# A change to a kernel

A Trainium2 kernel in raw Bass. Each change is traced through the code before it is run; then its result is given, and at the end why.

## The kernel

This version passes the check below. Parts that the changes do not touch are left out, as marked.

~~~python
import numpy as np
import concourse.bass as bass
from concourse import mybir
from contextlib import ExitStack
F32 = mybir.dt.float32
F32R = mybir.dt.float32r
I32 = mybir.dt.int32
ALU = mybir.AluOpType
ACT = mybir.ActivationFunctionType
AX = mybir.AxisListType
D = 192
DA = 128
# ... lines 13 to 35 left out
class Attention:
    def __init__(self, dram, kind, H, d, G, qk, qcol, vcol, C, dve_steps, scale=1.0, bias=None, vb=None, ob=None,
                 no=2, R=96, NC=2, low_rank=False, mix=False):
        self.dram, self.kind, self.H, self.d, self.G = dram, kind, H, d, G
        self.qk, self.qcol, self.vcol, self.C, self.dve_steps = qk, qcol, vcol, C, dve_steps
        self.scale, self.bias, self.vb, self.ob, self.no = scale, bias, vb, ob, no
        self.no_q = 4 if kind in ("performer", "causal") else NC
        self.R, self.NC, self.HCH, self.low_rank, self.mix = R, NC, H // NC, low_rank, mix
# ... lines 44 to 54 left out
SHAPE_COLS = Columns([("ident", 128), ("head16", 6), ("parity", 2), ("head32", 3), ("head64", 2), ("cos", SLOT), ("sin", SLOT),
                      ("causal", SLOT), ("halfnorm", D), ("rowcol", 10), ("outside", 1), ("order8", 8), ("fold", 64)])
# ... lines 57 to 68 left out
def vit_tower(nc, a, out, stop=99):
# ... lines 70 to 76 left out
    with ctx:
# ... lines 78 to 172 left out
        psum = ctx.enter_context(nc.psum_tensor("psum", [128, 8 * 512], F32))
        bank = [psum[:, 512 * j:512 * j + 512] for j in range(8)]
# ... lines 175 to 184 left out
        mix = {n: ctx.enter_context(nc.semaphore("mix_" + n)) for n in
               ("early", "factors", "logits", "scores", "s_out", "s_in", "s_all", "ranked", "m_out", "m_all", "shares",
                "pooled", "raised", "added", "kept", "mixed", "step")}
# ... lines 188 to 310 left out
                    nc.scalar.activation(dst[:, t, :], src[:, t, :], ACT.Identity, bias=rstd[:, 3, t:t + 1],
                                         scale=rstd[:, 2, t:t + 1])
            phases.append(beside(dict(vector=vector, scalar=scalar), *others))
        def statistics(dve, x, t, ready, count):
            dve.wait_ge(ready, count)
            nc.vector.bn_stats(stats[:, t, :], x[:, t, :]).then_inc(tile["stats"], 1)
        def mean_of(dve, t, before):
            dve.wait_ge(tile["stats"], before + t + 1)
            nc.vector.bn_aggr(mv[:, t, :], stats[:, t, :]).then_inc(tile["mean"], 1)
        def claim(name):
            made[name] += TILES
            return made[name] - TILES
        def keep_clock(o, n):
            for _ in range(n):
                nc.tensor.matmul(o[:, 0:CLOCK], shp[:, SHAPE_COLS["ident"]], shp[:, 0:CLOCK], start=True, stop=True)
        def transpose_b(o, x):
            ident = shp[:, SHAPE_COLS["ident"]]
            nc.tensor.transpose(o, x[:, DB:D], ident)
            return nc.tensor.transpose(o[0:DB, :], x[:, DA:D], ident)
        TBLK = [(0, 2), (2, 4), (6, 4), (10, 3)]
        TURNED = [(0, 4), (4, 4), (8, 4), (12, 1)]
        AHEAD_OF = dict(attention=[(0, 0), (6, 7), (4, 5), (2, 3)], experts=[(1, 1), (4, 5), (6, 7), (2, 3)])
        x_from = {}
        def packed_end(c):
            return min(TOK, SLOT * -(-max(c - 2, 0) // (SLOT - 1)))
        def x_made(eng, at, cols):
            group = [128 * (t0 + n) >= cols for t0, n in TBLK].index(True)
            eng.wait_ge(s["lo_full"].sem, at + group + 1)
        def features_phase(src, *others, ln=None, norm_of=None, plain=False, keep=None, gate=None, clear=False, ahead_of="attention", packed=False):
            on_dve = (1, 2)
            on_act = [i for i in range(4) if i not in on_dve]
            b = base(t_full=4, t_used=1 + len(on_dve), dve_step=1 if keep is not None else 0,
                     root=2 if keep is not None else 1, normed=len(on_act), hi_full=4, scale_full=1, lo_full=4,
                     hi_step=4 if ln else 0)
            means = made["means"]
            if gate:
                g_col, g_n = gate
                gate_raw = dat[:, DATA_COLS[g_col]].rearrange("p (k e) -> p k e", k=2)
                gate_at = gates_so_far[0]
                gates_so_far[0] += 2
            pieces = [p for o in others for p in o.get("high", ())]
            late_weights = any(o.get("late") for o in others)
            ident = shp[:, SHAPE_COLS["ident"]]
            def runs(i):
                t0, n = TBLK[i]
                a, e = 128 * t0, 128 * (t0 + n)
                if not packed:
                    return [(slice(a, e), lambda p: p)]
                first, last, w = -(-a // SLOT), e // SLOT, SLOT - 1
                out = []
                def run(image, slot, end):
                    x = 2 + w * image + slot - 1
                    m = SLOT * image + slot - a
                    out.append((slice(x, x + end - slot), lambda p: p[:, m:m + end - slot]))
                if a == 0:
                    out.append((slice(0, 2), lambda p: p[:, 0:1].to_broadcast([p.shape[0], 2])))
                if a % SLOT:
                    run(a // SLOT, max(a % SLOT, 1), SLOT)
                out.append((slice(2 + w * first, 2 + w * last),
                            lambda p: p[:, SLOT * first - a:SLOT * last - a].rearrange("p (m s) -> p m s", s=SLOT)[:, :, 1:SLOT]))
                if e % SLOT > 1:
                    run(last, 1, e % SLOT)
                return out
            def like(x, p):
                return x.rearrange("p (m s) -> p m s", s=SLOT - 1) if len(p.shape) == 3 else x
            def banks(i, n):
                first, second = AHEAD_OF[ahead_of][i]
# ... lines 378 to 383 stand in the diff
                    elif norm_of is not None:
                        pe.wait_ge(s["normed"].sem, b["normed"] + on_act.index(i) + 1)
                    pa, pbk = banks(i, n)
                    for j in range(n):
                        y = src[:, t0 + j, :]
                        nc.tensor.transpose(pa[:, 128 * j:128 * j + 128], y[:, 0:DA], ident)
                        ins = transpose_b(pbk[:, 128 * j:128 * j + 128], y)
                    ins.then_inc(s["t_full"].sem, 1)
                if norm_of is not None and not gate:
                    pe.wait_ge(s["hi_full"].sem, b["hi_full"] + 1)
                    if not plain:
                        pe.wait_ge(s["lo_full"].sem, b["lo_full"] + 1)
                    keep_clock(bank[AHEAD_OF[ahead_of][0][0]], 2)
            def scalar(act):
                def root():
                    act.wait_ge(tile["mean"], means)
                    nested = keep is not None
                    nc.scalar.activation(rstd[:, 1, :], mv[:, :, 1], ACT.Sqrt,
                                         bias=eps[:, 1:2] if nested else eps[:, 0:1],
                                         scale=1.0 + LN_EPS if nested else 1.0).then_inc(s["root"].sem, 1)
                def normalise(i):
                    t0, n = TBLK[i]
                    act.wait_ge(s["scale_full"].sem, b["scale_full"] + 1)
                    for t in range(t0, t0 + n):
                        ins = nc.scalar.activation(src[:, t, :], norm_of[:, t, :], ACT.Identity,
                                                   bias=rstd[:, 3, t:t + 1], scale=rstd[:, 2, t:t + 1])
                    ins.then_inc(s["normed"].sem, 1)
                def high(i):
                    t0, n = TBLK[i]
                    act.wait_ge(s["t_full"].sem, b["t_full"] + i + 1)
                    for part in range(2):
                        src_p = banks(i, n)[part]
                        c = slice(128 * t0, 128 * (t0 + n))
                        for o in ((feat[:, part, c], xb[:, c])[:part + 1] if ln else (x_f[:, part, c],) if plain else ((xa_hi, xb)[part][:, c],)):
                            if ln:
                                g = DATA_COLS.lo(ln) + part
                                ins = nc.scalar.activation(o, src_p, ACT.Identity, bias=dat[:, g + 2:g + 3],
                                                           scale=dat[:, g:g + 1])
                            elif packed:
                                for x, of in runs(i):
                                    p = of(src_p)
                                    ins = nc.scalar.activation(like((xa_hi, xb)[part][:, x], p), p, ACT.Identity)
                            else:
                                ins = nc.scalar.activation(o, src_p, ACT.Identity)
                    ins.then_inc(s["hi_full"].sem, 1)
                if norm_of is not None:
                    def piece(*which):
                        for p in which:
                            if p < len(pieces):
                                pieces[p](act)
                    preload(ACT.Sqrt)
                    if gate:
                        nc.scalar.activation(gw[:, :, 0:g_n], gate_raw, ACT.Identity).then_inc(gate_w, 1)
                    root()
                    normalise(on_act[0])
                    if keep is not None:
                        nc.scalar.activation(once[:, 1, :], mv[:, :, 1], ACT.Sqrt, bias=eps[:, 0:1])\
                            .then_inc(s["root"].sem, 1)
                    late = norm_of is None or late_weights
                    if not late:
                        piece(0)
                    for i in on_act[1:]:
                        normalise(i)
                    if not late:
                        piece(1)
                    high(0)
# ... lines 450 to 458 left out
            def vector(dve):
                def normalise(i):
                    t0, n = TBLK[i]
                    for t in range(t0, t0 + n):
                        ins = nc.vector.tensor_scalar(src[:, t, :], norm_of[:, t, :], mv[:, t, 0:1],
# ... lines 464 to 471 left out
                if norm_of is not None:
# ... lines 473 to 476 left out
                    dve.wait_ge(s["hi_full"].sem, b["hi_full"] + i + 1)
# ... lines 478 to 492 left out
            def inner(dve, part):
# ... lines 494 to 497 left out
                for t in range(9) if part == 0 else range(9, TILES):
                    nc.vector.tensor_scalar(keep[:, t, :], norm_of[:, t, :], mv[:, t, 0:1], once[:, 2, t:t + 1],
                                            ALU.subtract, ALU.mult)
            def gpsimd(pool):
# ... lines 502 to 505 left out
                if norm_of is not None:
# ... lines 507 to 509 left out
            if norm_of is None:
# ... lines 511 to 528 left out
        def gates(E, g_col, gb_col, kind, plain=False, packed=False):
            steps = {"softmax": 6, "top1": 10, "top2": 22}[kind]
# ... lines 531 to 584 left out
            def vector(dve):
# ... lines 586 to 604 left out
                if kind != "top2":
# ... lines 606 to 610 left out
                    if kind == "softmax":
# ... lines 612 to 640 left out
        def expert_weights(E, dram, after, spread=False, turned=False):
# ... lines 642 to 920 left out
        def experts_phase(E, dram, b1_col, b2_col, res, func, weights, gating=None, onto=None, stats_of=None):
# ... lines 922 to 925 left out
            updated = claim("updated") if onto is not None else None
            before = claim("means") if stats_of is not None else None
# ... lines 928 to 1038 left out
            def vector(dve):
                if low_of_first is not None:
# ... lines 1041 to 1065 left out
                def total(t):
                    done = s["y_used"].sem, b["y_used"] + TILES * E + t + 1
                    if onto is not None:
# ... lines 1069 to 1072 left out
                    if stats_of is not None:
                        statistics(dve, stats_of, t, *done)
                def gather(e, j, k):
                    last = isinstance(e, int) and e == E - 1
                    t0, nt = BLOCKS[k]
                    for t in range(t0, t0 + nt):
# ... lines 1079 to 1090 left out
                        if last and t and stats_of is not None:
                            mean_of(dve, t - 1, before)
                    if last and t == TILES - 1:
                        total(t)
                        if stats_of is not None:
# ... lines 1096 to 1102 left out
                        gather(e, j, k - 1)
                    gather(e, j, 3)
                over_experts(dve, body, 1 if E > 2 else 0)
            phases.append(dict(tensor=tensor, scalar=scalar, vector=vector, gpsimd=gpsimd, sync=sync))
        def route_tables():
            def sync(sp):
                sp.dma_start(rp[:, :], a["route_tables"]).then_inc(route["tables"], 16)
                sp.dma_start(x_ext[:, :, D:ROW], a["numbers"]).then_inc(route["tables"], 16)
            return dict(sync=sync)
        def routed_phase(pack, b2_col, res, gating, next_load):
            E, N = 8, PLACES
            updated, means_before = claim("updated"), claim("means")
            tri, ones, = rp[:, 0:128], rp[:, 128:256]
            upto = rp[:, 256:360].rearrange("p (e k) -> p e k", e=E)
            before = rp[:, 360:424].rearrange("p (e f) -> p e f", e=E)
            places = rp[0:1, 424:424 + E * N].rearrange("p (b e) -> p b e", e=E)
            chosen = gsc[:, 2, 0:TILES * E]
            c3 = chosen.rearrange("p (t e) -> p t e", e=E)
            inv = sml[:, 32:32 + TILES]
            rows_d, back_d = route_rows, route_back
            def sync(sp):
                sp.wait_ge(route["places"], 1)
                def of_expert(p):
                    e = sp.value_load(place[0:1, p:p + 1], min_val=0, max_val=E - 1)
                    return pack[bass.ds(e, 1)].rearrange("o p n -> p (o n)")
                def up_weights(p):
                    w, src = w_e[p % 4], of_expert(p)
                    sp.dma_start(w[:, 0:HID], src[:, 0:HID]).then_inc(w_up_in[p % 4], 16)
                    sp.dma_start(w[0:DB + 1, HID:2 * HID], src[0:DB + 1, HID:2 * HID]).then_inc(w_up_in[p % 4], 16)
                def down_weights(p):
                    w, src = w_e[p % 4], of_expert(p)
                    sp.dma_start(w[:, 2 * HID:RAW], src[:, 2 * HID:RAW]).then_inc(w_down_in[p % 4], 16)
                for p in range(3):
                    up_weights(p)
                    down_weights(p)
                sp.wait_ge(route["rows_out"], 16 * TILES)
                for q in range(N // 4):
                    sp.dma_start(x_in[:, 4 * q:4 * q + 4, :], rows_d[512 * q:512 * q + 512, :]
                                 .rearrange("(q p) n -> p q n", p=128)).then_inc(x_e_in[q], 16)
                    if q == 0:
                        up_weights(3)
                        down_weights(3)
                for p in range(4, N):
                    for ahead in range(p if p == 4 else p + 2, min(p + 3, N)):
                        sp.wait_ge(route["up_full"], 2 * (ahead - 4) + 2)
                        up_weights(ahead)
                    sp.wait_ge(route["y_full"], p - 3)
                    down_weights(p)
                next_load["sync"](sp)
                for j in range(4):
                    sp.wait_ge(y_out[j], 16 * (N // 4))
                for q, (t0, nt) in enumerate(BLOCKS):
                    sp.dma_start(y_tok[:, t0:t0 + nt, :], back_d[128 * t0:128 * (t0 + nt), :]
                                 .rearrange("(t p) d -> p t d", p=128)).then_inc(y_tok_in[q], 16)
            def gpsimd(pool):
                pool.wait_ge(route["rows_clear"], 16)
                pool.wait_ge(route["tables"], 32)
                pool.wait_ge(route["slots"], 1)
                for t in range(TILES):
                    nc.gpsimd.indirect_dma_start(rows_d[:, :], bass.IndirectOffsetOnAxis(slot[:, t:t + 1], 0),
                                                 x_ext[:, t, :], None).then_inc(route["rows_out"], 16)
                for p in range(N):
                    pool.wait_ge(route["y_kept"], p + 1)
                    pool.wait_ge(x_e_in[p // 4], 16)
                    nc.gpsimd.indirect_dma_start(
                        back_d[:, :], bass.IndirectOffsetOnAxis(x_in[:, p, D + 1:D + 2].bitcast(I32), 0),
                        y_e[p % 4][:, :], None).then_inc(y_out[p % 4], 16)
# ... lines 1170 to 1175 stand in the diff
                nc.tensor.matmul(bank[0][:, TILES * E:TILES * E + E], ones, last[:, TILES - 1, :], start=True, stop=True)
                nc.tensor.matmul(o, tri, chosen, start=True, stop=False)
                nc.tensor.matmul(o[:, E:], ones, last[:, 0:TILES - 1, :].rearrange("p t e -> p (t e)"),
                                 start=False, stop=True).then_inc(route["ranked"], 1)
                gating["tensor"][1](pe)
                gating["tensor"][2](pe)
                for t in range(TILES):
                    if t >= 4:
                        pe.wait_ge(route["b_used"], t - 3)
                    nc.tensor.matmul(bank[4 + t % 4][:, 0:D], gate_t[0:E, 128 * t:128 * t + 128],
                                     dat[0:E, DATA_COLS[b2_col]], start=True, stop=True).then_inc(route["b_full"], 1)
                pe.wait_ge(route["b_used"], TILES)
                ident = shp[:, SHAPE_COLS["ident"]]
                def turn(p):
                    if p % 4 == 0:
                        pe.wait_ge(x_e_in[p // 4], 16)
                    if p >= 1:
                        pe.wait_ge(route["x_kept"], p)
                    nc.tensor.transpose(bank[7][:, 0:128], x_in[:, p, 0:DA], ident)
                    nc.tensor.transpose(bank[7][0:DB + 1, 128:256], x_in[:, p, DA:D + 1], ident)\
                        .then_inc(route["x_turned"], 1)
                def up(p):
                    pe.wait_ge(w_up_in[p % 4], 32 * (p // 4 + 1))
                    pe.wait_ge(route["x_kept"], p + 1)
                    w, x = w_e[p % 4], x_t[p % 3]
                    for half in range(2):
                        if p >= 2:
                            pe.wait_ge(route["hid_full"], 2 * (p - 2) + half + 1)
                        o, c = bank[2 * (p % 2) + half][:, 0:384], 384 * half
                        nc.tensor.matmul(o, x[:, 0:128], w[:, c:c + 384], start=True, stop=False)
                        nc.tensor.matmul(o, x[0:DB + 1, 128:256], w[0:DB + 1, HID + c:HID + c + 384], start=False,
                                         stop=True).then_inc(route["up_full"], 1)
                def turn_hidden(p):
                    for half in range(2):
                        pe.wait_ge(route["hid_full"], 2 * p + half + 1)
                        if p >= 1:
                            pe.wait_ge(route["h_kept"], 2 * (p - 1) + half + 1)
                        for m in range(3):
                            c = 384 * half + 128 * m
                            ins = nc.tensor.transpose(bank[4 + half][:, 128 * m:128 * m + 128], h_s[p % 2][:, c:c + 128], ident)
                        ins.then_inc(route["h_turned"], 1)
                def down(p):
                    pe.wait_ge(w_down_in[p % 4], 16 * (p // 4 + 1))
                    if p >= 1:
                        pe.wait_ge(route["y_kept"], p)
                    for m in range(HC):
                        if m % 3 == 0:
                            pe.wait_ge(route["h_kept"], 2 * p + m // 3 + 1)
                        ins = nc.tensor.matmul(bank[6][:, 0:D], h_e[p % 2][:, m, :],
                                               w_e[p % 4][:, 2 * HID + D * m:2 * HID + D * m + D],
                                               start=m == 0, stop=m == HC - 1)
                    ins.then_inc(route["y_full"], 1)
                pe.wait_ge(route["slots"], 1)
                keep_clock(bank[0], 16)
                turn(0)
                turn(1)
                up(0)
                for p in range(N):
                    if p + 2 < N:
                        turn(p + 2)
                    if p + 1 < N:
                        up(p + 1)
                    turn_hidden(p)
                    if p >= 1:
                        down(p - 1)
                down(N - 1)
            def scalar(act):
# ... lines 1243 to 1268 left out
                link(nc.vector.tensor_tensor(w9, nbl[:, 0, :].unsqueeze(1).to_broadcast([128, E, E]), before, ALU.mult))
                link(nc.vector.tensor_reduce(nbl[:, 1, :], w9, AX.X, ALU.add))
                w10 = wide[0:1, 0:E * N].rearrange("p (b e) -> p b e", e=E)
                link(nc.vector.tensor_tensor(w10, nbl[0:1, 1, :].unsqueeze(1).to_broadcast([1, N, E]), places, ALU.is_le))
                link(nc.vector.tensor_reduce(place_f[:, :], w10, AX.X, ALU.add))
                link(nc.vector.tensor_scalar(place_f[:, :], place_f[:, :], float(E - 1), None, ALU.min))
                nc.vector.tensor_copy(place[:, :], place_f[:, :]).then_inc(route["places"], 1)
                link(nc.vector.tensor_tensor(nbl[:, 2, :], nbl[:, 1, :], nbl[:, 0, :], ALU.subtract))
                w11 = wide[:, 0:TILES * E].rearrange("p (t e) -> p t e", e=E)
                link(nc.vector.scalar_tensor_tensor(
                    w11, nbl[:, 2, :].unsqueeze(1).to_broadcast([128, TILES, E]), 128.0,
                    bank[0][:, 0:TILES * E].rearrange("p (t e) -> p t e", e=E), ALU.mult, ALU.add))
                link(nc.vector.tensor_tensor(w11, w11, c3, ALU.mult))
                link(nc.vector.tensor_reduce(slot_f[:, :], w11, AX.X, ALU.add))
                nc.vector.tensor_copy(slot[:, :], slot_f[:, :]).then_inc(route["slots"], 1)
                for t in range(TILES):
                    dve.wait_ge(route["b_full"], t + 1)
                    nc.vector.tensor_tensor(res[:, t, :], bank[4 + t % 4][:, 0:D], res[:, t, :], ALU.add)\
                        .then_inc(route["b_used"], 1)
                def keep_x(p):
                    dve.wait_ge(route["x_turned"], p + 1)
                    if p >= 3:
                        dve.wait_ge(route["up_full"], 2 * (p - 2))
                    nc.vector.tensor_copy(x_t[p % 3][:, 0:128], bank[7][:, 0:128])
                    nc.vector.tensor_copy(x_t[p % 3][0:DB + 1, 128:256], bank[7][0:DB + 1, 128:256])\
                        .then_inc(route["x_kept"], 1)
                def keep_hidden(p):
                    for half in range(2):
                        dve.wait_ge(route["h_turned"], 2 * p + half + 1)
                        if p >= 2:
                            dve.wait_ge(route["y_full"], p - 1)
                        nc.vector.tensor_copy(h_e[p % 2][:, 3 * half:3 * half + 3, :],
                                              bank[4 + half][:, 0:384].rearrange("p (m n) -> p m n", m=3))\
                            .then_inc(route["h_kept"], 1)
                def keep_y(p):
                    dve.wait_ge(route["y_full"], p + 1)
                    if p >= 4:
                        dve.wait_ge(y_out[p % 4], 16 * (p // 4))
                    nc.vector.tensor_copy(y_e[p % 4][:, :], bank[6][:, 0:D]).then_inc(route["y_kept"], 1)
                keep_x(0)
                keep_x(1)
                for p in range(N):
                    if p + 2 < N:
                        keep_x(p + 2)
                    keep_hidden(p)
                    if p >= 1:
                        keep_y(p - 1)
                keep_y(N - 1)
                for q, (t0, nt) in enumerate(BLOCKS):
                    dve.wait_ge(y_tok_in[q], 16)
                    for t in range(t0, t0 + nt):
                        nc.vector.scalar_tensor_tensor(res[:, t, :], y_tok[:, t, :], inv[:, t:t + 1], res[:, t, :],
                                                       ALU.mult, ALU.add).then_inc(tile["updated"], 1)
                    for t in range(t0, t0 + nt):
                        statistics(dve, res, t, tile["updated"], updated + t + 1)
                    for t in range(t0, t0 + nt):
                        mean_of(dve, t, means_before)
            phases.append(dict(tensor=tensor, scalar=scalar, vector=vector, gpsimd=gpsimd, sync=sync))
        def quantise_phase(x):
            b = base(dve_step=10, t_full=1, job_full=1)
            v = x[:, :, :].rearrange("p t d -> p (t d)")
            q = y_tok[:, :, :].rearrange("p t d -> p (t d)")
            top, one, sc, inv = (sml[:, 150 + j:151 + j] for j in range(4))
            def tensor(pe):
                pe.wait_ge(s["dve_step"].sem, b["dve_step"] + 1)
                nc.tensor.transpose(bank[0][0:1, 0:128], top, shp[:, SHAPE_COLS["ident"]])\
                    .then_inc(s["t_full"].sem, 1)
# ... lines 1336 to 1341 stand in the diff
                dve.wait_ge(s["t_full"].sem, b["t_full"] + 1)
                link(nc.vector.tensor_reduce(one[0:1, :], bank[0][0:1, 0:128], AX.X, ALU.max))
                link(nc.vector.tensor_scalar(one[0:1, :], one[0:1, :], 1.0 / 127.0, None, ALU.mult))
                link(nc.vector.tensor_scalar(one[0:1, :], one[0:1, :], 1e-8, None, ALU.max))
                dve.wait_ge(s["job_full"].sem, b["job_full"] + 1)
                link(nc.vector.tensor_copy(sc, bank[1][:, 0:1]))
                link(nc.vector.reciprocal(inv, sc))
                magic = 1.5 * 2.0 ** 23
                link(nc.vector.tensor_scalar(q, v, inv, magic, ALU.mult, ALU.add))
                link(nc.vector.tensor_scalar(q, q, magic, 127.0, ALU.subtract, ALU.min))
                link(nc.vector.tensor_scalar(q, q, -128.0, sc, ALU.max, ALU.mult))
                link(nc.vector.tensor_tensor(q, q, v, ALU.subtract))
                nc.vector.tensor_tensor(v, v, q, ALU.add)
            phases.append(dict(tensor=tensor, vector=vector))
        mask_b = spare_low[:, 0:TOK]
        mask_row = wp_hi[0:1, MIXED_END:MIXED_END + TOK]
        bias_hi, bias_lo = (wp_hi[0:1, MIXED_END + TOK + D * j:MIXED_END + TOK + D * j + D] for j in range(2))
        KEEP = max(1, int(round(0.15 * SLOT)))
        turn_d = nc.dram_tensor("turn", (2, TOK), F32).ap()
        s_b = spare_low[:, TOK:2 * TOK]
        s_row = o_f[0:1, 0:TOK]
        shares = o_f[:, 4 * 416:6 * 416].rearrange("p (c n) -> p c n", c=2)
        by_k = k_t[:, :, :].rearrange("p c n -> p (c n)")
        early = by_k[0:IMG, 832:832 + SLOT * SLOT].rearrange("p (t u) -> p t u", u=SLOT)
        s26, m26 = by_k[0:IMG, 1508:1508 + SLOT], by_k[0:IMG, 1534:1534 + SLOT]
        flat_gate = gate[:, :, :].rearrange("p t e -> p (t e)")
        same = flat_gate[0:IMG, 0:SLOT * SLOT // 2].rearrange("p (t u) -> p t u", u=SLOT)
        less = rel_a[0:IMG, :, :].rearrange("p h s -> p (h s)")[:, 0:SLOT * SLOT // 2].rearrange("p (t u) -> p t u", u=SLOT)
        total = flat_gate[:, 344:360]
        pooled = sml[:, 0:2 * IMG].rearrange("p (c m) -> p c m", c=2)
        def scores_of(k):
            return turn_d[k, :].rearrange("(m t) -> m t", t=SLOT)
        def on_all(k):
            line = turn_d[k:k + 1, :]
            return bass.AP(line.tensor, line.offset, [[0, 128], [1, TOK]])
        def attention_weights(cfg, after, parts=False, cleared=False):
            cols = 2 * cfg.C + (cfg.no + (2 if cfg.mix else 0)) * D
            low_rank = cfg.low_rank
            parts = parts or low_rank
            b = base(att_in=0 if low_rank else 16, att_hi=2 if parts else 1, att_ready=1, pool_step=1)
            n, QW = 4 * cfg.G * SLOT, 4 * cfg.G * SLOT + 8
            pads = [xs[:, p, :, :].rearrange("p j (m s) -> p (j m) s", s=32)[:, :, SLOT:32] for p in range(3)] + [p[:, :, SLOT:32] for p in p_t] + [v_x[:, :]]
            pads += [q_t[:, 0:cfg.no_q * QW].rearrange("p (c n) -> p c n", n=QW)[:, :, n:QW], rel_a[:, :, 20:32]]
            def sync(sp):
                if low_rank:
                    return
                sp.wait_ge(s["phase_done"].sem, 3 * after)
                sp.dma_start(wp_raw[:, 0:cols], a[cfg.dram]).then_inc(s["att_in"].sem, 16)
            def weights_in(eng):
                if low_rank:
                    eng.wait_ge(factors["moved"], 5)
                    eng.wait_ge(factors["out_in"], 16)
                else:
                    eng.wait_ge(s["att_in"].sem, b["att_in"] + 16)
            def high(act, p):
                weights_in(act)
                c = slice(cols // 2 * p, cols // 2 * (p + 1))
                nc.scalar.activation(wp_hi[:, c], wp_raw[:, c], ACT.Identity).then_inc(s["att_hi"].sem, 1)
            def scalar(act):
                if not parts:
                    weights_in(act)
                    nc.scalar.activation(wp_hi[:, 0:cols], wp_raw[:, 0:cols], ACT.Identity)\
                        .then_inc(s["att_hi"].sem, 1)
            def gpsimd(pool):
                for m in () if cleared else pads[:-3]:
                    nc.gpsimd.memset(m.bitcast(F32) if m.dtype == F32R else m, 0.0)
                if not cleared:
# ... lines 1409 to 1425 left out
        def early_load(cfg, raw_home, after):
            cols = 2 * cfg.C + (cfg.no + (2 if cfg.mix else 0)) * D
            def sync(sp):
                if after is not None:
# ... lines 1430 to 1494 left out
        def attention(cfg, res, *others, stats_too=True):
# ... lines 1496 to 1505 left out
            twice = 2 if cfg.kind == "causal" else 1
            if G == 4:
# ... lines 1508 to 1523 left out
                if cfg.kind == "causal":
# ... lines 1525 to 1545 left out
            if cfg.kind == "causal":
# ... lines 1547 to 1569 left out
            tiled = cfg.kind in ("softmax", "log2", "causal")
# ... lines 1571 to 1583 left out
            b = base(job_full=len(jobs), job_used=len(jobs), staged=3 * 16, bd_zero=1, bd_full=16, bd_low=32, k_done=NI, s_full=16,
                     s_used=16, z_full=16, p_full=16, px_full=16, av_full=16 * halves, av_used=16 * halves,
                     o_split=NI, it_dve=C * NI, qk_ready=4 * NI if cfg.kind == "causal" else 2 * NI, rel_table=5 * rel_kind, t_full=TILES, t_used=TILES)
            s_free, s_free_at = (s["z_full"], b["z_full"]) if cfg.kind == "softmax" else (s["s_used"], b["s_used"])
# ... lines 1588 to 1661 left out
                        ins = nc.gpsimd.tensor_tensor(feat[:, c, tc], feat[:, c, tc], shares[:, c, sc], ALU.add)
                    ins.then_inc(mix["added"], 1)
                    pool.wait_ge(mix["added"], i + 1)
                else:
                    if i == 0:
                        pool.wait_ge(mix["m_all"], 16)
                    nc.gpsimd.tensor_copy(mask_row[:, ti], mask_b[0:1, ti])
                    nc.gpsimd.tensor_scalar(shares[:, 0, :], mask_b[:, ti], -1.0, 1.0, ALU.mult, ALU.add)\
                        .then_inc(mix["kept"], 1)
                    pool.wait_ge(mix["kept"], i + 1)
                    for c, tc, sc, mc in parts:
                        ins = nc.gpsimd.tensor_tensor(feat[:, c, tc], feat[:, c, tc], shares[:, 0, sc], ALU.mult)
                    ins.then_inc(mix["mixed"], 1)
                    pool.wait_ge(mix["mixed"], i + 1)
            def gpsimd(pool):
                if rel_kind:
                    nc.gpsimd.memset(rel_table, 0.0).then_inc(s["rel_table"].sem, 1)
                    pool.wait_ge(s["rel_table"].sem, b["rel_table"] + 1)
                    for k in range(4):
                        nc.gpsimd.tensor_copy(rel_table[32 * k:32 * k + 20, 64 * k:64 * k + 64],
                                              dat[32 * k:32 * k + 20, DATA_COLS["tabv"]])\
                            .then_inc(s["rel_table"].sem, 1)
                    pool.wait_ge(s["rel_table"].sem, b["rel_table"] + 5)
                def stage(t):
                    x_made(pool, x_at, 104 * t + 104)
                    if t > 1:
                        pool.wait_ge(s["job_full"].sem, b["job_full"] + at["v", t - 2, halves - 1] + 1)
                    for p, x in enumerate((xa_hi, xa_lo, xb)):
                        o = xs[:, p, t % 2, :].rearrange("p (m s) -> p m s", s=32)[:, :, 0:SLOT]
                        nc.gpsimd.tensor_copy(o, x[:, 104 * t:104 * t + 104].rearrange("p (m s) -> p m s", s=SLOT))\
                            .then_inc(s["staged"].sem, 1)
                def blocks(t):
                    pool.wait_ge(s["staged"].sem, b["staged"] + 3 * min(t + 2, 16))
                    pool.wait_ge(s["px_full"].sem, b["px_full"] + t + 1)
                    if t > 1:
                        pool.wait_ge(s["av_full"].sem, b["av_full"] + halves * (t - 1))
                    for im in (2, 3):
                        r = slice(32 * im, 32 * im + 32)
                        nc.gpsimd.tensor_copy(p_bd[t % 2][r, :, SLOT * im:SLOT * im + SLOT],
                                              p_x[t % 2][r, 0:H, 0:SLOT]).then_inc(s["bd_low"].sem, 1)
                        pool.wait_ge(s["bd_low"].sem, b["bd_low"] + 2 * t + im - 1)
                stage(0)
                stage(1)
                pool.wait_ge(s["bd_zero"].sem, b["bd_zero"] + 1)
                if rel_kind:
                    output_weights(pool, cfg)
                for t in range(16):
                    blocks(t)
                    if t < 14:
                        stage(t + 2)
                    if cfg.mix:
                        i, g = divmod(t, G)
                        if g == 0 and i:
                            mixing(pool, i - 1, "keep")
                        elif g:
                            mixing(pool, i, ("shares", "raise", "add")[g - 1])
                if cfg.mix:
                    mixing(pool, NI - 1, "keep")
            ready = s["att_ready"].at
            cleared_by = clearings[0]
            def tensor(pe):
                pe.wait_ge(s["att_ready"].sem, ready)
                def job(*name):
                    pe.wait_ge(s["job_used"].sem, b["job_used"] + at[name] - 1)
                    return bank_of(at[name])
                def used(*name):
                    pe.wait_ge(s["job_used"].sem, b["job_used"] + at[name] + 1)
# ... lines 1729 to 1736 stand in the diff
                        pe.wait_ge(s["k_done"].sem, b["k_done"] + i + 1)
                        used(last_qk[0], i, last_qk[1])
                    if tiled:
                        for c in range(NC):
                            kx = key_rows(i, c * pairs, pairs).rearrange("p (u n) -> p u n", n=n)
                            w = pairs * SLOT
                            for im in range(4):
                                m = SLOT * (4 * g + im)
                                q0 = qcols(c, i).start + m
                                for r in range(3):
                                    rows, x = slice(32 * r, 32 * r + 32), c * w
                                    ins = nc.tensor.matmul(bank[3 + r][32 * im:32 * im + 32, x:x + w],
                                                           q_t[rows, q0:q0 + 32], kx[rows, :, m:m + SLOT],
                                                           start=True, stop=True)
                        ins.then_inc(s["s_full"].sem, 1)
                        return
                    o = bank[4 + g % 2]
                    for c in range(NC):
                        kx = key_rows(i, c * HCH, HCH).rearrange("p (h n) -> p h n", n=n)
                        w = HCH * SLOT
                        for im in range(4):
                            m = SLOT * (4 * g + im)
                            q0 = qcols(c, i).start + m
                            ins = nc.tensor.matmul(o[32 * im:32 * im + 32, c * w:(c + 1) * w],
                                                   q_t[0:R, q0:q0 + 32], kx[:, :, m:m + SLOT],
                                                   start=True, stop=True)
                    ins.then_inc(s["s_full"].sem, 1)
                def rel_scores(i, g):
                    o = job("rel", G * i + g, 0)
                    for c in range(NC):
                        for im in range(4):
                            m = SLOT * (4 * g + im)
                            ins = nc.tensor.matmul(o[32 * im:32 * im + 32, 40 * c:40 * c + 40],
                                                   q_t[0:R, c * QW + m:c * QW + m + 32],
                                                   dat[0:R, DATA_COLS["tabk"]], start=True, stop=True)
                    ins.then_inc(s["job_full"].sem, 1)
                def mass(t):
                    pe.wait_ge(s["px_full"].sem, b["px_full"] + t + 1)
                    o = job("mass", t, 0)
                    for k in range(3):
                        ins = nc.tensor.transpose(o[:, 128 * k:128 * k + 128],
                                                  rel_a[:, 4 * k:4 * k + 4, :].rearrange("p h s -> p (h s)"),
                                                  shp[:, SHAPE_COLS["ident"]])
                    ins.then_inc(s["job_full"].sem, 1)
                def values(t, g):
                    used("v", t, halves - 1)
                    pe.wait_ge(s["bd_full"].sem, b["bd_full"] + t + 1)
                    pe.wait_ge(s["bd_low"].sem, b["bd_low"] + 2 * (t + 1))
                    def product(o, h, strip, start, stop):
                        return nc.tensor.matmul(o[cell * strip:cell * strip + cell, :], value_cell(g % 2, h),
                                                p_bd[g % 2][:, place(h), :], start=start, stop=stop)
                    for v in range(halves):
                        unit = halves * t + v
                        pe.wait_ge(s["av_used"].sem, b["av_used"] + unit - NA + 1)
                        ob = bank[av_banks[unit % NA]]
                        if no == 2:
                            low_heads = H * 2 // 3
                            for c in range(2):
                                for y in range(in_cell):
                                    for strip in range(4):
                                        h = in_cell * strip + y if c == 0 else low_heads + in_cell * (strip % 2) + y
                                        ins = product(ob[:, 104 * c:104 * c + 104], h, strip, y == 0, y == in_cell - 1)
                        else:
                            if v == 0:
                                pe.wait_ge(s["rel_table"].sem, b["rel_table"] + 5)
                                used("mass", t, 0)
                            for k in range(3):
# ... lines 1804 to 1841 left out
                def project_out(i):
                    if rel_kind and i == 0:
                        pe.wait_ge(wide_in["out_ready"], 1)
                    if cfg.mix and i == NI - 1:
                        pe.wait_ge(s_free.sem, s_free_at + 16)
                        keep_clock(bank[4], 10)
# ... lines 1848 to 1911 left out
            def scalar(act):
# ... lines 1913 to 1916 left out
                def projections(i, ys):
                    if cfg.kind == "causal" and i:
# ... lines 1919 to 2021 left out
                exps = cfg.kind in ("softmax", "rel", "causal")
# ... lines 2023 to 2043 left out
            def vector(dve):
# ... lines 2045 to 2118 left out
                def shift(t, g):
# ... lines 2120 to 2134 left out
                            .then_inc(s["s_used"].sem, 1)
                        return
                    if cfg.kind == "log2":
# ... lines 2138 to 2140 left out
                                                       ALU.subtract).then_inc(s["s_used"].sem, 1)
                        dve.wait_ge(s["s_used"].sem, b["s_used"] + t + 1)
# ... lines 2143 to 2150 left out
                    if cfg.kind == "causal":
                        mask = shp[:, SHAPE_COLS["causal"]].unsqueeze(1).unsqueeze(1).to_broadcast(n4)
                        nc.vector.tensor_tensor(z_as, sc, mask, ALU.add).then_inc(s["s_used"].sem, 1)
                        dve.wait_ge(s["s_used"].sem, b["s_used"] + t + 1)
# ... lines 2155 to 2179 left out
                                                ALU.add).then_inc(s["s_used"].sem, 1)
                        dve.wait_ge(s["s_used"].sem, b["s_used"] + t + 1)
# ... lines 2182 to 2192 left out
                        dve.wait_ge(s["s_used"].sem, b["s_used"] + t + 1)
# ... lines 2194 to 2288 left out
            for name, uses in (("s_used", cfg.kind != "softmax"), ("z_full", cfg.kind in ("softmax", "rel", "causal")),
                               ("p_full", cfg.kind != "performer"),
                               ("qk_ready", cfg.kind in ("performer", "causal"))):
# ... lines 2292 to 2297 left out
        l0 = Attention("L0_att", "causal", 6, 32, 4, [(k, c) for k in ("q", "qr", "k", "kr") for c in range(2)],
# ... lines 2299 to 2302 left out
        l2f = Attention("L2_fat", "softmax", dve_steps=17, scale=0.25, bias="L2f", vb="L2f_vb", ob="L2f_ob", **std)
        l3a = Attention("L3_att", "log2", dve_steps=25, bias="L3a", vb="L3a_vb", ob="L3a_ob", **std)
        l3f = Attention("L3_fat", "softmax", dve_steps=19, scale=0.25, bias="L3f", vb="L3f_vb", ob="L3f_ob", mix=True,
# ... lines 2306 to 2311 left out
        features_phase(n_tok, attention_weights(l0, 1), norm_of=h_tok, clear=True)
        load, split, w = expert_weights(32, a["L0_exp"], scores_done(), turned=True)
        attention(l0, h_tok, load)
        features_phase(n_tok, split, norm_of=h_tok, gate=("L0_g", 32), ahead_of="experts", packed=True)
        g = gates(32, "L0_g", "L0_gb", "softmax", packed=True)
        turned_experts_phase(32, a["L0_exp"], "L0_b1", "L0_b2", h_tok, ACT.Gelu, w, g)
        features_phase(n_tok, relative_weights(l1, len(phases)), norm_of=h_tok, clear=True)
        attention(l1, h_tok)
        features_phase(x_ext[:, :, 0:D], dict(sync=lambda sp, n=len(phases): sp.wait_ge(s["phase_done"].sem, 3 * n)), route_tables(), norm_of=h_tok, plain=True)
# ... lines 2321 to 2323 left out
        features_phase(n_tok, early_split(l2a, o_f, cleared=False), load, norm_of=h_tok, clear=True)
        attention(l2a, h_tok)
        kept = features_phase(n_tok, early_split(l2f, spare_low, cleared=True), ln="ln_L2f1", norm_of=h_tok, keep=y_tok, clear=True)
        load, split, w = expert_weights(1, a["L2_mlp"], scores_done())
        attention(l2f, y_tok, load, kept, stats_too=False)
        features_phase(y_tok, split, ahead_of="experts")
# ... lines 2330 to 2332 left out
        features_phase(n_tok, load, split, ln="ln_L2f2", norm_of=y_tok, gate=("L2_g", 4), ahead_of="experts")
# ... lines 2334 to 2341 left out
        kept = features_phase(n_tok, early_split(l3f, spare_low, cleared=True), ln="ln_L3f1", norm_of=h_tok, keep=y_tok, clear=True)
        load, split, w = expert_weights(1, a["L3_mlp"], scores_done())
        attention(l3f, y_tok, load, kept)
        features_phase(n_tok, split, ln="ln_L3f2", norm_of=y_tok, ahead_of="experts")
# ... lines 2346 to 2400 left out
def shape_pack():
# ... lines 2402 to 2416 left out
    o[:, SHAPE_COLS["causal"]] = np.where(np.arange(SLOT)[None] > q[:, None], -BIG, 0)
# ... lines 2418 to 2479 left out
def layout(i):
# ... lines 2481 to 2556 left out
    def att(name, qkv, o):
        o = pad2(o).reshape(128, -1) if o.shape[0] == D else \
            o.reshape(-1, 128, D).transpose(1, 0, 2).reshape(128, -1)
        arrays[name] = np.concatenate([pad2(qkv).reshape(128, -1), o], 1) if qkv is not None else o
# ... lines 2561 to 2576 left out
    arrays["earlier"] = np.tile((t[None, :] < t[:, None]).astype(f).reshape(1, -1), (IMG, 1))
# ... lines 2578 to 2591 left out
~~~

## The check

Each version is built for the chip and then run in the instruction-level simulator with its race detector on. The run must end, and the outputs must be finite and agree with the reference within bounds. A version can fail by a data race, a semaphore race, a deadlock, NaN or inf, wrong values, a read of memory that it has not written, or a refusal by the build. The simulator fills memory that was never written with NaN and refuses most reads of bytes that still belong to an earlier tile. The race detector takes semaphore waits and drains, with what follows from them, as order. Queue order serves between TensorE's matmuls and transposes, except in the row-tile case below; on another engine it does not order a compute instruction's write after an earlier compute instruction's read, whatever the distance. It also counts as data races, when nothing orders them, two engines on one PSUM bank and 32-partition quadrant, reads included; two matmuls from different row tiles of one tiling mode into one bank and quadrant; and two Pool instructions in which different Q7 cores both read or both write the same 16 partitions, the cores being counted from each operand's start partition. A wait on an engine's compute instruction covers its earlier compute instructions. Most reads of SBUF or PSUM bytes last written under another tensor's name are refused, padding included.

## Change 1, to the kernel above

~~~diff
--- before.py
+++ after.py
@@ -378,6 +378,8 @@
                 y = 128 * n if first == second else 0
                 return bank[first][:, 0:128 * n], bank[second][:, y:y + 128 * n]
             def tensor(pe):
+                if norm_of is not None:
+                    keep_clock(bank[AHEAD_OF[ahead_of][0][0]], 2)
                 for i, (t0, n) in enumerate(TBLK):
                     if norm_of is not None and i in on_dve:
                         pe.wait_ge(s["t_used"].sem, b["t_used"] + 2 + on_dve.index(i))
@@ -1170,6 +1172,7 @@
             def tensor(pe):
                 gating["tensor"][0](pe)
                 pe.wait_ge(route["tables"], 32)
+                keep_clock(bank[4], 4)
                 pe.wait_ge(route["counted"], 1)
                 o = bank[0][:, 0:TILES * E]
                 last = cum[0]
@@ -1336,6 +1339,7 @@
                 pe.wait_ge(s["dve_step"].sem, b["dve_step"] + 4)
                 nc.tensor.matmul(bank[1][:, 0:1], row[0:1, ROW_COLS["ones"]], one[0:1, :], start=True, stop=True)\
                     .then_inc(s["job_full"].sem, 1)
+                keep_clock(bank[4], 6)
             def vector(dve):
                 link = chain(dve, s["dve_step"], [b["dve_step"]])
                 link(nc.vector.tensor_reduce(top, v, AX.X, ALU.max, apply_absolute_value=True))
@@ -1729,8 +1733,8 @@
                 def scores(i, g):
                     t = G * i + g
                     pe.wait_ge(s_free.sem, s_free_at + t - (0 if tiled else 1))
-                    if g == 0 and cfg.kind == "causal" and i == 0:
-                        keep_clock(bank[4], 8)
+                    if g == 0 and i == 0 and cfg.kind in ("causal", "softmax", "log2"):
+                        keep_clock(bank[4], 8 if cfg.kind == "causal" else 3)
                     if cfg.mix and t == 0:
                         pe.wait_ge(mix["scores"], 1)
                     if g == 0:
~~~

### Trace

1. The hunks, in order.
   - Hunk 1, `features_phase.tensor`: when `norm_of` is given, two clock matmuls go ahead of the `TBLK` loop. They write columns 0:CLOCK of bank 0 (`attention`) or bank 1 (`experts`) and read `shp`. No wait is added.
   - Hunk 2, `routed_phase.tensor`: four clock matmuls into bank 4, between the `tables` and `counted` waits.
   - Hunk 3, `quantise_phase.tensor`: six into bank 4, after the bank 1 matmul.
   - Hunk 4, `scores`: three into bank 4 for softmax and log2 at i = 0, g = 0. Causal keeps 8.

2. Operands. `keep_clock` is `nc.tensor.matmul(o[:, 0:CLOCK], shp[:, SHAPE_COLS["ident"]], shp[:, 0:CLOCK], start=True, stop=True)`. TensorE reads SBUF and writes PSUM, the same form as the existing calls, so it is legal. The loads of `shp` are left out. The matmul carries no semaphore, so no count changes and no wait can lose its increment.

3. Hunk 1, previous order. Block 0 is not in `on_dve = (1, 2)`, so its branch is `pe.wait_ge(s["normed"].sem, b["normed"] + on_act.index(i) + 1)`, that is base + 1. ScalarE raises `normed` in `normalise(0)`, after `root()`, whose `act.wait_ge(tile["mean"], means)` covers all statistics of the previous phase. Those follow the residual updates: `mean_of` waits on `stats`, and `statistics` waits on the update. That chain put the first PSUM write behind the earlier phase's final PSUM readers. The new matmuls come before it.

4. Does something else hold PE at the end of the phase before? In `routed_phase`, bank 0 last takes `up(14)` or `up(15)`, according to the parity of N. `turn_hidden(N - 1)` waits `hid_full` up to 2N, so the bank 0 readers are finished. The last unread bank is 6, from `down(N - 1)`. An attention features phase writing bank 0 after this one closes safely.

5. The same question after `attention(l0, h_tok, load)`, followed by `features_phase(n_tok, split, norm_of=h_tok, gate=("L0_g", 32), ahead_of="experts", packed=True)`. The new write is to bank 1. Jobs are paced by `pe.wait_ge(s["job_used"].sem, b["job_used"] + at[name] - 1)`. With job number k, PE starts k when k − 1 jobs are used, so job k − 1 may still be unread. That is a rotation of two buffers, and after the final job both may be unread.

6. Which two banks? `bank_of` and the end of `project_out` are left out. Tiled scores name `bank[3 + r]`, banks 3 to 5, and the others `bank[4 + g % 2]`; `av_banks` takes more of the remainder. Banks 0 and 1 are the natural job pair, though no printed line fixes this. If the output projection uses jobs, the residual addition reads bank 1 on another engine while PE has already gone on to the next phase. PE would have to wait for its own last outputs for this to be safe, and none of the printed lines does that. The same shape recurs before `ln="ln_L3f2"`, also bank 1.

7. Could the phase boundary hold PE? `phase_done` is seen only in sync-side waits such as `sp.wait_ge(s["phase_done"].sem, 3 * after)`. The printed lines show no barrier that holds PE. The Trainium skill's PSUM page says that two engines on one bank and quadrant collide, even at disjoint columns, so a narrow CLOCK does not help. The suspicion stays open on the unseen bank map and leans towards a fault.

8. Hunk 2. Bank 4 was last used by the plain features phase, for block 2, read by ScalarE only in `high`. `gating["tensor"][0]` is left out; logits for all tokens would need all four `hi_full`. Later writes to bank 4 hold behind `counted`. No fault is shown.

9. Hunk 3. The wait for `dve_step` + 4 covers DVE's four links: the absolute maximum, the bank 0 reduce, and two scalings. Link 1 follows DVE's earlier work, so DVE's older reads of bank 4 are finished. ScalarE's older reads are not shown, but the values in `v` depend on the completed residual.

10. Hunk 4. At t = 0 the wait is `s_free_at + 0` for a tiled kind, already met by earlier phases. The clock matmuls precede `k_done` and `used(last_qk...)`, which formerly guarded the first write to bank 4. Features block 2 leaves bank 4 to `high(2)` on ScalarE and, when not plain, probably to the low part on DVE. Image group 0 has 416 columns and needs only blocks 0 and 1, so `lo_full` for block 2 is not implied. Job pacing drains ScalarE or DVE, whichever evacuates the projections; that split is left out. A second possible unordered write.

11. No deadlock, space or value fault appears: the clock results are overwritten by `start=True` products or transposes. The leading fault is a PSUM bank race from hunk 1, ahead of the `normed` wait, with hunk 4 second. The bank map being unseen leaves room for a pass. The forecast is a data race.

Verdict before the run: it fails with a data race (chance of passing: 30 in 100).

### Result

The version failed with a data race.

~~~text
PsumBankConflict: PSUM bank conflict (core 0): PE WRITE(psum) and the earlier DVE READ(psum) both use PSUM bank 4, partitions 0-31, and nothing orders them: the earlier instruction is DVE instruction #4283 and engine PE is only synchronized with DVE instructions through #4282.
Prior Instruction I-12081 : DVE TensorTensor wait:S[hi_full]>=99 out=[dt.float32r@xa_lo_set+768:[[1672, 128], [1, 512]]] in=[dt.float32@psum_set+2048:[[4096, 128], [1, 512]], dt.float32@xa_hi_set+768:[[1672, 128], [1, 512]]] op=AluOpType.subtract 
Current Instruction I-24160 :  PE Matmult wait:S[s_used]>=112 out=[dt.float32@psum_set+2048:[[4096, 128], [1, 428]]] in=[dt.float32@shp_set:[[494, 128], [1, 428]], dt.float32@shp_set:[[494, 128], [1, 128]]] start_tensor_calc=True stop_tensor_calc=True tile_size=(128, 128) tile_position=(0, 0) 
~~~

## Trying a fix

Step 10 found this fault. The DVE subtract reads bank 4 and writes `xa_lo` from column 768, which is `TBLK` block 2; the 428-column PE matmul behind `s_used` >= 112 is hunk 4's `keep_clock`, likely for log2, issued before `k_done` and `used(last_qk...)`.

~~~diff
--- before.py
+++ after.py
@@ -1734,6 +1734,6 @@
                     t = G * i + g
                     pe.wait_ge(s_free.sem, s_free_at + t - (0 if tiled else 1))
-                    if g == 0 and i == 0 and cfg.kind in ("causal", "softmax", "log2"):
-                        keep_clock(bank[4], 8 if cfg.kind == "causal" else 3)
+                    if g == 0 and i == 0 and cfg.kind == "causal":
+                        keep_clock(bank[4], 8)
                     if cfg.mix and t == 0:
                         pe.wait_ge(mix["scores"], 1)
@@ -1741,4 +1741,6 @@
                         pe.wait_ge(s["k_done"].sem, b["k_done"] + i + 1)
                         used(last_qk[0], i, last_qk[1])
+                    if g == 0 and i == 0 and cfg.kind in ("softmax", "log2"):
+                        keep_clock(bank[4], 3)
                     if tiled:
                         for c in range(NC):
~~~

The three matmuls now stand behind every wait that guarded the first score products, and for these tiled kinds those products write bank 4 in all four quadrants with no further wait. Causal keeps its old place, and no count changes. The remaining risk is a fault hidden behind this one: hunk 1 writes bank 1 before `normed`, notably before `ln="ln_L3f2"`. Chance of passing: 77 in 100.

The patched version passed the check.

The run confirms that the new place closes the conflict and that no hidden fault shows in the simulator; the patched version was not run on a chip. The patch cures the fault and adds no wait. It gives up the three matmuls' filling of the wait for `k_done` and the last job. Causal's old `keep_clock(bank[4], 8)` still precedes those waits. It passed the check in the first version and in the patched one, so no run shows a fault there. No run tested hunks 1 to 3 alone. The kind is log2: the message's wait is on `s_used`, while the printed `s_free` line gives softmax `z_full`, and the change left causal's call as it was.

## Why change 1 failed

The deciding rule is that two engines on one PSUM bank and quadrant need an order, and a wait for the value at which a semaphore starts the phase orders nothing after the increments that reached that value. The check's message states the conflict, and the Trainium skill's PSUM page gives the hardware rule. Before the change, `k_done` and `used(last_qk[0], i, last_qk[1])` stood ahead of the first bank 4 write in `scores` for this kind. The patch moved the clock matmuls behind these two waits and passed, so at least one of them gives the order. Which one is not shown, since the lines that raise the two semaphores are left out. That page measures collisions returning wrong data, and PE could also overwrite the transposed block before DVE reads it, so a chip is exposed too (not run).

The trace in hindsight. Step 10 decided it: the wait is already met, the new matmuls precede `k_done`, and block 2 leaves bank 4 to a low part on DVE. Step 11 ranked this second.

Step 11 is false in "The leading fault is a PSUM bank race from hunk 1": the message names bank 4 in `scores`, hunk 4. The patched version keeps hunk 1, so its simulator run shows no conflict there, which settles the doubt of steps 5 to 7 for the checker only. Those steps rested on the left-out bank map, and "natural job pair" was a guess.

Step 4 is false in "`up(14)` or `up(15)`": `2 * (p % 2) + half` gives bank 0 to even p only, so p = 15 uses banks 2 and 3. N is not printed. Step 9 is loose in "two scalings": the fourth link is a maximum with `1e-8`; its count of four links stands.

The patched version does not have the hunk 4 fault.

To carry over. When clock-keeping matmuls are added ahead of a phase's real waits, check whether the wait before them asks for more than the semaphore's starting value, and list every engine that may still read that PSUM bank from the phase before.
